# A change to a kernel

A Trainium2 kernel in raw Bass. Each change is traced through the code before it is run; then its result is given, and at the end why.

## The inputs

From the reference program:

~~~python
kernel_name = 'mk_gnn_resnorm_d2_gnn_r8_8ad2d4'
~~~

The reference program's inputs, by name, type and shape:

~~~text
x: float32 [6250, 256]
src: int32 [200000]
dst: int32 [200000]
edge_weight: float32 [200000]
L0_gnn_W: float32 [256, 256]
L1_gnn_Wp: float32 [256, 20]
L1_gnn_bp: float32 [20]
L1_gnn_gp: float32 [20]
L1_gnn_betap: float32 [20]
L1_gnn_Wk: float32 [400, 256]
L1_gnn_bk: float32 [256]
L1_gnn_gk: float32 [256]
L1_gnn_betak: float32 [256]
L1_gnn_We: float32 [512, 1]
L1_gnn_be: float32 [1]
L1_gnn_Wn: float32 [256, 256]
L1_gnn_bn: float32 [256]
L1_gnn_W_ih: float32 [768, 256]
L1_gnn_W_hh: float32 [768, 256]
L1_gnn_b_ih: float32 [768]
L1_gnn_b_hh: float32 [768]
L1_gnn_g_ln: float32 [256]
L1_gnn_beta_ln: float32 [256]
L1_gnn_Wc: float32 [512, 256]
L1_gnn_bc: float32 [256]
L1_gnn_gc: float32 [256]
L1_gnn_betac: float32 [256]
~~~

## The kernel

This version passes the check below. Parts that the changes do not touch are left out, as marked.

~~~python
from contextlib import ExitStack
import concourse.bass as bass
from concourse import mybir
P = 128
D = 256
K = 20
G = 4
GE = G * P
EPS = 1e-5
FAR = 1 << 24
MSG = D + 1
KA = K + 1
ROW = D + 1 + KA + 1
PS0, NA0 = D + 1, ROW - 1
HC = D + 1
# ... lines 16 to 19 left out
SG = 16
# ... lines 21 to 27 left out
AX_X = mybir.AxisListType.X
F32 = mybir.dt.float32
F32R = mybir.dt.float32r
I32 = mybir.dt.int32
U32 = mybir.dt.uint32
U8 = mybir.dt.uint8
ENG = mybir.EngineType
class Chain:
# ... lines 36 to 44 left out
    def loop_ended(self, start, n, per):
        assert self.taken == per, (self.taken, per)
        self.done = start + n * per
def at(a, i, n=1, step=1):
    if isinstance(i, int):
        return a[:, i * step:i * step + n]
    return a[:, bass.ds(i * step, n)]
def is_zero(i):
    return isinstance(i, int) and i == 0
def rows(a, i, n=P):
    return a[i * P:i * P + n, :] if isinstance(i, int) else a[bass.ds(i * P, n), :]
def gnn_program(nc, io, V, E, EP):
    NT = -(-V // P)
    VL = V - (NT - 1) * P
    NB = NT + NT % 2
    ET = E // EP
# ... lines 61 to 66 stand in the diff
    LO = 32
    HI = -(-(NT * P) // (BN * LO))
    BP = HI * LO
    NS = -(-((E + P * NBK) // P) // (SG * UN)) * UN
    TE = NS * SG
    BLK = E // P + 1
    MP = -(-TE // P)
    TM = MP * P
# ... lines 75 to 77 left out
    assert BP == TSR * TSC and RB * RES <= BP and NBK <= RB * RES and TE - SG >= (E + P * NBK) // P
    NA = NT * MSG
    MASKW = -(-NB * ET // 4)
    SPARE = max(MASKW, NA + G * MSG)
    assert E == EP * ET and ET == SL * SC and GP <= P and EP <= P and NB <= P
    with ExitStack() as ctx:
        def sb(name, shape, dt=F32):
            return ctx.enter_context(nc.sbuf_tensor(name, shape, dt))
        def sem(name):
            return ctx.enter_context(nc.semaphore(name))
        erec_dram = nc.dram_tensor("erec_dram", [BLK * P, 2], F32).ap()
        tile_dram = nc.dram_tensor("tile_dram", [TM], I32).ap()
        tilef_dram = nc.dram_tensor("tilef_dram", [2, TM], F32).ap()
        first_dram = nc.dram_tensor("first_dram", [2, BP], F32).ap()
        sums_of_dram = nc.dram_tensor("sums_of_dram", [BP * BN], F32).ap()
        m_dram = nc.dram_tensor("m_dram", [NT * P, KA * HC], F32).ap()
        hist_dram = nc.dram_tensor("hist_dram", [(NS - 1) * QN, 2 * MSG], F32).ap()
        rec_dram = nc.dram_tensor("rec_dram", [E + GE, 4], F32).ap()
        slot_dram = nc.dram_tensor("slot_dram", [EP, ET], F32).ap()
        msg_dram = nc.dram_tensor("msg_dram", [E + GE, MSG], F32).ap()
        tab_dram = nc.dram_tensor("tab_dram", [NT * P, ROW], F32).ap()
# ... lines 99 to 106 stand in the diff
            used = [0]
            def cut(*shape):
                n = 1
                for s in shape:
                    n *= s
                v = arena[:, used[0]:used[0] + n]
                used[0] += n
                if len(shape) == 2:
                    v = v.rearrange("p (a b) -> p a b", a=shape[0])
                if len(shape) == 3:
                    v = v.rearrange("p (a b c) -> p a b c", a=shape[0], b=shape[1])
                return v
            return cut
# ... lines 120 to 129 stand in the diff
        oh_lo, oh_hi = c(2, SC, LO), c(2, SC, HI)
        diag, per_hi, spread = c(4, HI), c(HI), c(HI, LO)
        bcnt, bend, tend, short_b, next_b, tiles_i = [c(BP) for _ in range(6)]
        tjunk = [c(BP) for _ in range(3)]
        tbk, tblock, tnode = [c(MP) for _ in range(3)]
        trow_i = c(MP).bitcast(I32)
        c = cutter(arena_n[:, 2 * NA - 2000:])
# ... lines 137 to 143 stand in the diff
        lo_f, hi_f = scan
        lohi_i = prod[0].bitcast(I32)
        recs = arena_r[0:EP, 0:4 * ET]
        erecs = arena_r[0:EP, 4 * ET:6 * ET]
        falls = erecs[:, 0:ET]
        c = cutter(arena_r)
        src_of, local_of = c(TE).bitcast(I32), c(TE)
        m_row = c(TE)[0:1].bitcast(I32)
        mark = arena_r[:, 3 * TE:]
        c = cutter(mark)
        oh_t = c(2, GE)
        c = cutter(mark)
        block_recs = c(4, P, 2)
        c = cutter(mark)
# ... lines 158 to 164 stand in the diff
        c = cutter(arena_e)
        dst_i, src_i = c(ET)[0:EP].bitcast(I32), c(ET)[0:EP].bitcast(I32)
        w_f, dloc = c(ET)[0:EP], c(ET)[0:EP]
        src_slot = c(ET)[0:EP]
        c = cutter(arena_e)
        next_slot, running = c(NT * P)[0:1], c(4)[0:1]
        some_dst, some_slot = c(ET)[0:1].bitcast(I32), c(ET)[0:1]
        slot_f = arena_e[0:EP, 0:ET]
# ... lines 173 to 184 stand in the diff
        lgm, e1, cm, cb, cx, ex_c = [c(P) for _ in range(6)]
        hrow = arena_n[:, 0:2 * NA]
        c = cutter(arena_e)
        hgb = c(2, SG, MSG + 1)
        ps_k, ps_c = c(MSG), c(MSG)
        c = cutter(arena_e)
        gln_b, bln_b, gc_b, bc_b, ctx_f, wa, wb, ya, yb, outb = [c(D) for _ in range(10)]
        xf, xr = [[c(D) for _ in range(2)] for _ in range(2)]
        cat, tr4, cat_t, rz, bias_r, brz_r, bcr_r = c(2 * D), c(4 * P), c(4 * P), c(2 * D), c(4 * D), c(2 * D), c(D)
# ... lines 194 to 214 stand in the diff
        tix = sb("tix", [P, MP])
        lo_mask, hi_mask = sb("lo_mask", [P, LO]), sb("hi_mask", [P, 4])
        digit_i, digit_f = sb("digit_i", [P, 2], I32), sb("digit_f", [P, 2])
        idxq = sb("idxq", [P, 4, G], I32)
        idxs = sb("idxs", [P, UN, SG], I32)
        sloc_i = sb("sloc_i", [P, G], I32)
        wt_b = sb("wt_b", [1, ROW])
# ... lines 222 to 227 left out
        block_of, node_of = sb("block_of", [P, MP], I32), sb("node_of", [P, MP])
# ... lines 229 to 243 left out
        pool_steps, dve_steps, act_steps = sem("pool_steps"), sem("dve_steps"), sem("act_steps")
# ... lines 245 to 247 left out
        s_map, s_mapst, s_mapld = sem("tile_map_ready"), sem("maps_stored"), sem("tile_map_loaded")
# ... lines 249 to 254 left out
        s_rowld, s_recs = sem("rows_and_left_loaded"), sem("records_loaded")
# ... lines 256 to 259 left out
        m_out = [sem(f"m_scattered{q}") for q in range(4)]
# ... lines 261 to 303 left out
        HEAD = 4
        def last_loop(engine, body, before=None, after=None):
# ... lines 306 to 309 left out
            with engine.Fori(0, pairs) as it:
# ... lines 311 to 315 left out
                after(pairs)
            for t in range(1 + 2 * pairs, NT):
# ... lines 318 to 331 stand in the diff
            return recq[:, u, :].rearrange("p (j f) -> p j f", f=4)
        def over_nodes(a):
            return a.unsqueeze(2).broadcast_to([P, G, P])
        iota_g = iota[:, :].unsqueeze(1).broadcast_to([P, G, P])
        def grouped(a):
            return a.rearrange("p (j n) -> p j n", j=G)
        def past(engine, sem, n):
            if not isinstance(n, int) or n > 0:
                engine.wait_ge(sem, n)
        def own(a):
            return a[:, 0:4 * (GE // 4 + BN)].rearrange("p (s x) -> p s x", s=ST)[:, :, 0:GE // 4].rearrange(
# ... lines 343 to 355 left out
        def earlier(it, main, n):
            g, u, _ = main
# ... lines 358 to 360 left out
        def _(sp):
            sp.dma_start(dst_i, io["dst"].rearrange("(p t) -> p t", p=EP)).then_inc(s_in, 16)
            sp.dma_start(next_i[0:EP - 1, :], io["dst"].rearrange("(p t) -> p t", p=EP)[1:EP, 0:1],
                         allow_slow_non_contiguous=True).then_inc(s_in, 16)
            sp.dma_start(src_i, io["src"].rearrange("(p t) -> p t", p=EP)).then_inc(s_in, 16)
            sp.dma_start(w_f, io["edge_weight"].rearrange("(p t) -> p t", p=EP)).then_inc(s_in, 16)
            def map_edge_tiles():
                sp.wait_ge(s_tmap, 1)
                sp.dma_start(tile_dram.rearrange("(p m) -> p m", p=P), trow_i).then_inc(s_mapst, 16)
                for i, m in enumerate((tbk, tnode)):
                    sp.dma_start(tilef_dram[i].rearrange("(p m) -> p m", p=P), m).then_inc(s_mapst, 16)
                for i, m in enumerate((tjunk[0], tend)):
                    sp.dma_start(first_dram[i:i + 1, :], m[0:1, :]).then_inc(s_mapst, 16)
                sp.wait_ge(s_mapst, 48 + 80)
                with nc.allow_non_contiguous_dma("maps turned"):
                    sp.dma_start(tile_bk[:, 0, :], tilef_dram[1, 0:TE].rearrange("(g i) -> i g", i=SG)).then_inc(s_tmapld, 16)
# ... lines 377 to 380 left out
                sp.wait_ge(s_tmapld, 16 * (BN + 2))
            for k in range(2):
# ... lines 383 to 395 stand in the diff
            sp.dma_start(erec_dram[E:BLK * P, :], no_edge[0:BLK * P - E, :]).then_inc(s_tailst, 16)
            sp.wait_ge(s_sums, 1)
            sp.dma_start(sums_of_dram.rearrange("(p c) -> p c", p=TSR), sums_of.rearrange("p c n -> p (c n)")).then_inc(s_mapst, 16)
            sp.wait_ge(s_mapst, 192)
            sp.dma_start(sums_row[:, 0, :], sums_of_dram[0:NT * P].rearrange("(t p) -> p t", p=P),
                         allow_slow_non_contiguous=True).then_inc(s_tmapld, 16)
            sp.wait_ge(s_packed, 6)
            sp.dma_start(erec_dram[0:E, :].rearrange("(p t) f -> p (t f)", p=EP), erecs).then_inc(s_recst, 16)
            sp.dma_start(rec_dram[0:E, :].rearrange("(p t) f -> p (t f)", p=EP), recs).then_inc(s_recst, 16)
            xv = x_all.rearrange("p (t c) -> p t c", c=MSG)
            sp.dma_start(xv[:, 0:NT - 1, 0:D],
                         io["x"][0:(NT - 1) * P, :].rearrange("(t p) d -> p t d", p=P)).then_inc(s_x, 16)
# ... lines 408 to 437 stand in the diff
                sp.wait_ge(n_ma, 5 * t + 3)
                sp.sem_inc(e_gate, 1)
# ... lines 440 to 450 left out
                sp.dma_start(rows(m_dram, t)[:, low:KA * HC], arena_e[:, low:KA * HC]).then_inc(n_m1, 16)
# ... lines 452 to 464 left out
            with sp.Fori(1, NT - 1) as t:
                store_m(t - 1, t)
            store_m(NT - 2, None)
            store_row(NT - 1)
# ... lines 469 to 474 stand in the diff
                sp.dma_start(hist_dram[bass.ds(g * QN, QN), :], acc[0:QN, u % 2, :]).then_inc(e_hist[u % 2], 16)
            def load_m(it):
                for u in range(UN):
                    _, row_m = nc.values_load_multi_w_load_instructions(
                        m_row[0:1, bass.ds(it * (UN * SG) + u * SG, SG)], engines=[ENG.SP], min_val=0, max_val=KM * (NBK - 1),
                        skip_runtime_bounds_check_because="the buckets are clamped to their number")
                    for s in range(ST):
                        past(sp, e_h, it * (UN * SG) + (u * SG + (s + 1) * G - SG))
                        sp.sem_inc(e_gate, 1)
                        for i in range(s * G, (s + 1) * G):
                            sp.dma_start(m_ring[0:KM, i, :], m_rows[bass.ds(row_m[i], KM), :]).then_inc(e_mld[s], 16)
# ... lines 486 to 488 left out
            with sp.Fori(1, NS // UN) as it:
# ... lines 490 to 499 left out
            for dst, name in ((gln_b, "g_ln"), (bln_b, "beta_ln"), (gc_b, "gc"), (bc_b, "betac")):
                sp.dma_start(dst, io["L1_gnn_" + name].partition_broadcast(P)).then_inc(f_w, 16)
            sp.dma_start(gk_col[:, 0, :], io["L1_gnn_gk"].rearrange("(c p) -> p c", p=P),
                         allow_slow_non_contiguous=True).then_inc(f_w, 16)
# ... lines 504 to 507 left out
            sp.dma_start(bcr_r[0:1, :], io["L1_gnn_bc"].unsqueeze(0)).then_inc(f_w, 16)
# ... lines 509 to 527 left out
        def _(pool):
            step = Chain(pool, pool_steps)
            step(nc.gpsimd.memset(ident[:, :], 0.0))
            step(nc.gpsimd.affine_select(out=ident[:, :], in_=ident[:, :], compare_op=ALU.not_equal, fill=1.0,
                                         base=0, pattern=[[-1, P]], channel_multiplier=1))
            step(nc.gpsimd.memset(before, 1.0))
            step(nc.gpsimd.affine_select(out=before, in_=before, compare_op=ALU.is_gt, fill=0.0,
                                         base=0, pattern=[[1, P]], channel_multiplier=-1))
# ... lines 536 to 541 stand in the diff
            step(nc.gpsimd.memset(minus_half[:, :], -0.5))
            step(nc.gpsimd.memset(eps_c[:, :], EPS))
            step(nc.gpsimd.iota(tix[:, :], [[1, MP]], base=0, channel_multiplier=MP,
                                allow_small_or_imprecise_dtypes=True))
            step(nc.gpsimd.iota(iota_sg[:, :], [[1, NS]], base=0, channel_multiplier=0,
                                allow_small_or_imprecise_dtypes=True))
            step(nc.gpsimd.iota(pcol[:, 0:1], [[1, 1]], base=0, channel_multiplier=1,
                                allow_small_or_imprecise_dtypes=True))
            step(nc.gpsimd.iota(pcol[:, 1:2], [[1, 1]], base=100, channel_multiplier=100,
                                allow_small_or_imprecise_dtypes=True))
            step(nc.gpsimd.iota(node6[:, :], [[BN, TSC]], base=0, channel_multiplier=BN * TSC,
                                allow_small_or_imprecise_dtypes=True))
# ... lines 554 to 556 left out
            step(nc.gpsimd.iota(own_rows(sel[:, :]), [[G, ST], [1, G], [0, BN]], base=0, channel_multiplier=0,
                                allow_small_or_imprecise_dtypes=True))
            step(nc.gpsimd.memset(n_of[:, :], 999.0))
            step(nc.gpsimd.iota(own_rows(n_of[:, :]), [[0, ST], [0, G], [1, BN]], base=0, channel_multiplier=0,
                                allow_small_or_imprecise_dtypes=True))
            step(nc.gpsimd.memset(ones[:, :], 1.0))
            nc.gpsimd.memset(gate[:, :], 0.0).then_inc(s_const, 1)
            pool.sem_inc(m_gate, HEAD)
            def count_and_place():
# ... lines 566 to 588 left out
                with pool.Fori(0, EP) as p:
# ... lines 590 to 599 left out
                    nc.gpsimd.dma_start(slot_dram[bass.ds(p, 1), :], some_slot).then_inc(s_chunkst, 16)
# ... lines 601 to 606 left out
            with pool.If(nc.values_load(moved_i[0:1, 0:1], engines=[ENG.Pool], min_val=0, max_val=E,
                                        skip_runtime_bounds_check_because="a count of edges") > 0):
                count_and_place()
                with pool.Fori(0, SL) as it:
# ... lines 611 to 621 left out
                    for i in range(SC):
                        nc.gpsimd.indirect_dma_start(
                            out=rec_dram, in_=stage[0:EP, 4 * i:4 * i + 4], in_offset=None,
                            out_offset=bass.IndirectOffsetOnAxis(ap=sidx[0:EP, i:i + 1].bitcast(U32), axis=0),
                        ).then_inc(s_scat, 16)
                        nc.gpsimd.indirect_dma_start(
                            out=erec_dram, in_=stage[0:EP, 4 * SC + 2 * i:4 * SC + 2 * i + 2], in_offset=None,
                            out_offset=bass.IndirectOffsetOnAxis(ap=sidx[0:EP, i:i + 1].bitcast(U32), axis=0),
                        ).then_inc(s_scat, 16)
                    pool.wait_ge(s_scat, 32 * SC * (it + 1))
            pool.sem_inc(s_order, 1)
            pool.wait_ge(s_tailst, 48)
            for m in range(MP):
                if m >= 4:
                    pool.wait_ge(s_tturn, m - 3)
                nc.gpsimd.indirect_dma_start(
                    out=block_recs[:, m % 4].rearrange("p e f -> p (e f)"), out_offset=None,
# ... lines 639 to 645 stand in the diff
                    nc.gpsimd.tensor_tensor(gate[:, u:u + 1], ones[:, 0:1], ones[:, 1:2], ALU.mult).then_inc(m_gate, 1)
                    for j in range(G):
                        nc.gpsimd.indirect_dma_start(
                            out=msg_dram, in_=msgs[:, u, j, :], in_offset=None,
                            out_offset=bass.IndirectOffsetOnAxis(ap=idxq[:, u, j:j + 1].bitcast(U32), axis=0),
                            bounds_check=E - 1, oob_is_err=False,
                        ).then_inc(m_out[u], 16)
# ... lines 653 to 687 left out
        def _(act):
# ... lines 689 to 691 left out
            act.dma_start(bk_b[:, :], io[L1 + "bk"].partition_broadcast(P)).then_inc(s_wt, 16)
            act.dma_start(wt_b[:, 0:D], io[L1 + "bn"].unsqueeze(0)).then_inc(s_wt, 16)
            act.dma_start(wt_b[:, D:D + 1], io[L1 + "be"].unsqueeze(0)).then_inc(s_wt, 16)
            act.dma_start(wt_b[:, PS0:PS0 + K], io[L1 + "bp"].unsqueeze(0)).then_inc(s_wt, 16)
            act.dma_start(gk_b[:, :], io[L1 + "gk"].partition_broadcast(P)).then_inc(s_wt, 16)
            for dst, name in ((betak_b, "betak"), (gp_b, "gp"), (betap_b, "betap")):
                act.dma_start(dst[:, :], io[L1 + name].partition_broadcast(P)).then_inc(s_wt, 16)
# ... lines 699 to 704 left out
            with nc.allow_non_contiguous_dma("columns of weights"):
# ... lines 706 to 708 left out
                act.dma_start(wt[:, :, ROW - 1:ROW], io[L1 + "We"][D:2 * D, :].rearrange("(c p) d -> p c d", p=P)).then_inc(s_wt, 16)
# ... lines 710 to 712 left out
            for m in range(MP):
                n = turned_tiles(m)
                act.wait_ge(s_tturn, m + 1)
                nc.scalar.activation(local_of[:, m:TE:MP], ps[:, 4 + m % 2, 0:n], ACT.Copy).then_inc(s_tloc, 1)
            act.sem_inc(m_msg, HEAD)
            def weigh(it):
                for u in range(4):
                    g, q = it * 4 + u, u % 2
                    act.wait_ge(m_oht, nth(g, HEAD))
                    nc.scalar.activation(oh_t[:, q, :], ps[:, q, :], ACT.Copy).then_inc(m_ohts, 1)
                    if not is_zero(it):
                        act.wait_ge(m_out[u], 16 * G * it)
                    for j in range(G):
                        act.wait_ge(m_x, nth(g * 4 + j))
# ... lines 727 to 733 stand in the diff
                if not is_zero(t):
                    act.wait_ge(n_m0 if u < 5 else n_m1, 16 * t)
                nc.scalar.activation(m_st[:, 2 * u:2 * u + 2, 1:HC], ps[:, 4 + u % 4, :].rearrange("p (h d) -> p h d", h=2),
# ... lines 737 to 740 left out
            def sums_rows(t):
                past(act, n_at, t)
                nc.scalar.activation(sums_sb, at(agg_all, t, D, MSG), ACT.Copy).then_inc(n_sums, 1)
# ... lines 744 to 755 left out
            def table_rows(t):
# ... lines 757 to 759 left out
                nc.scalar.activation(row, ps[:, 3, 0:ROW], ACT.Copy).then_inc(n_hv, 1)
# ... lines 761 to 783 left out
            act.wait_ge(a_add, nth(NG - 1, HEAD))
# ... lines 785 to 806 left out
            def copied(q):
# ... lines 808 to 810 left out
                nc.scalar.activation(hgb[:, u % 2, i, 0:HC], ps[:, bank_of(i), 0:HC], ACT.Copy).then_inc(e_hga, 1)
# ... lines 812 to 825 left out
            def context_rows(g):
                act.wait_ge(e_pc, (g + 1) * SG)
                past(act, e_k2, g)
                nc.scalar.activation(ps_c, ps[:, 5, 0:MSG], ACT.Copy).then_inc(e_ps, 1)
            def kron_rows(g):
                act.wait_ge(e_pk, (g + 1) * SG)
                past(act, e_k2, g)
                nc.scalar.activation(ps_k, ps[:, 4, 0:MSG], ACT.Copy).then_inc(e_ps, 1)
# ... lines 834 to 906 left out
        def _(dve):
# ... lines 908 to 910 left out
            tt, ts, stt = nc.vector.tensor_tensor, nc.vector.tensor_scalar, nc.vector.scalar_tensor_tensor
            step(nc.vector.memset(wt_b[:, NA0 - 1:NA0], 1.0))
            nc.vector.memset(wt_b[:, NA0:ROW], 0.0).then_inc(s_wzero, 1)
            dve.wait_ge(s_in, 64)
# ... lines 915 to 921 stand in the diff
                step(ts(digit_i[:, 1:2], digit_i[:, 0:1], LO - 1, None, ALU.bitwise_and))
                step(nc.vector.tensor_copy(digit_f[:, 1:2], digit_i[:, 1:2]))
                step(ts(lo_mask[:, :], iota[:, 0:LO], digit_f[:, 1:2], None, ALU.is_equal))
                step(ts(digit_i[:, 1:2], digit_i[:, 0:1], 5, None, ALU.arith_shift_right))
                step(nc.vector.tensor_copy(digit_f[:, 1:2], digit_i[:, 1:2]))
                step(ts(hi_mask[:, :], iota[:, 0:4], digit_f[:, 1:2], None, ALU.is_equal))
                step(ts(sel[:, :], sel[:, :], pcol[:, 0:1], None, ALU.is_equal))
                step(nc.vector.tensor_copy(bk_f, dst_i))
                step(ts(bk_f, bk_f, (BN - 1) / 2, 1.0 / BN, ALU.subtract, ALU.mult))
                step(ts(bk_f, bk_f, ROUND, ROUND, ALU.add, ALU.subtract))
                step(nc.vector.tensor_copy(bk_i, bk_f))
                step(ts(lohi_i, bk_i, 5, None, ALU.arith_shift_right))
# ... lines 934 to 936 left out
                def digits_of(b, q):
# ... lines 938 to 940 left out
                    tt(oh_hi[0:EP, q], at(hi_f, b, SC, SC).unsqueeze(2).broadcast_to([EP, SC, HI]),
                       iota[0:EP, 0:HI].unsqueeze(1).broadcast_to([EP, SC, HI]), ALU.is_equal).then_inc(s_lo, 1)
# ... lines 943 to 951 left out
                tt(spread, per_hi.unsqueeze(2).broadcast_to([P, HI, LO]),
                   lo_mask[:, :].unsqueeze(1).broadcast_to([P, HI, LO]), ALU.mult).then_inc(s_spread, 1)
            def map_buckets():
                dve.wait_ge(s_bsums, 1)
                tiles = tjunk[2]
# ... lines 957 to 985 left out
                nc.vector.memset(tjunk[0][:, NBK:BP], float(2 * TE)).then_inc(s_tmap, 1)
# ... lines 987 to 990 left out
            def map_slots():
# ... lines 992 to 1007 left out
                tt(sums_of[:, :, :], last_t[:, 1, :].unsqueeze(2).broadcast_to([TSR, TSC, BN]),
                   iota[0:TSR, 0:BN].unsqueeze(1).broadcast_to([TSR, TSC, BN]), ALU.add).then_inc(s_sums, 1)
# ... lines 1010 to 1013 left out
            for k, ids in enumerate((dst_i, src_i)):
                if k == 1:
                    count_buckets()
                    map_buckets()
                    dve.wait_ge(s_mapst, 48 + 80)
                    map_slots()
                step(ts(bk_i, ids, 7, None, ALU.arith_shift_right))
                step(nc.vector.tensor_copy(bk_f, bk_i))
                with dve.Fori(0, NB) as b:
                    ts(at(mask8, b, ET, ET), bk_f, at(iota[0:EP, :], b), 0.0, ALU.is_equal, ALU.add,
                       accum_out=at(cnt[0:EP, :], b)).then_inc(s_counted, 1)
                dve.wait_ge(s_totals, k + 1)
                step(nc.vector.tensor_copy(total[:, 0:NB], ps[:, 4, 0:NB]))
                step(nc.vector.memset(total[:, NB:NB + 1], 0.0))
                step(nc.vector.tensor_tensor_scan(base[:, :], ones[:, 0:NB], total[:, 0:NB], 0.0, ALU.mult, ALU.add))
# ... lines 1029 to 1057 stand in the diff
                for q in range(2):
                    m = at(mask8, it * 2 + q, ET, ET)
                    step(nc.vector.tensor_tensor_scan(scan[q], one_row, m, at(base[0:EP, :], it * 2 + q),
                                                      ALU.mult, ALU.add))
                    dve.wait_ge(s_psum, nth(it * 2 + (q - 2), HEAD))
                    tt(prod[q], scan[q], m, ALU.mult).then_inc(s_prod, 1)
            step.loop_ended(held, NB // 2, 2)
            dve.wait_ge(s_prod, NB)
            dve.wait_ge(s_psum, nth(NB - 1, HEAD))
            step(nc.vector.tensor_copy(src_slot, ps[0:EP, 0:4, :].rearrange("p b c -> p (b c)")[:, 0:ET]))
            nc.vector.memset(x_all[:, (NT - 1) * MSG:NT * MSG], 0.0).then_inc(s_tail, 1)
# ... lines 1069 to 1094 left out
            sign, size = junk[:, 0, 0:D], junk[:, 1, 0:D]
# ... lines 1096 to 1108 left out
            dve.wait_ge(s_rowld, 80)
            def local_nodes(m):
                dve.wait_ge(s_tload[m % 4], 16 * (m // 4 + 1))
                local = block_recs[:, m % 4, :, 1]
                ts(local, local, node_of[:, m:m + 1], None, ALU.subtract).then_inc(s_local, 1)
            def turned_sources(m):
                n = turned_tiles(m)
                dve.wait_ge(s_tturn, m + 1)
                nc.vector.tensor_copy(src_of[:, m:TE:MP], ps[:, 2 + m % 2, 0:n]).then_inc(s_tsrc, 1)
# ... lines 1118 to 1122 left out
            held = step.done
            def prepare_messages(it):
                step.loop(held, it, 28)
                for u in range(4):
                    g, q = it * 4 + u, u % 2
                    if not is_zero(it):
# ... lines 1129 to 1139 stand in the diff
                    step(nc.vector.tensor_copy(idxq[:, u, :], rec(u)[:, :, 3]))
                    step(nc.vector.tensor_copy(sloc_i[:, :], rec(u)[:, :, 0]))
# ... lines 1142 to 1165 stand in the diff
                    mask_pads(g + 1, (u + 1) % 4)
                    dve.wait_ge(a_sum, nth(g - 1, HEAD))
                    onehot(oh[:, 1 - q, 0:GE], msgs[:, (u + 1) % 4, :, D]).then_inc(a_oh, 1)
                    dve.wait_ge(a_sum, nth(g, HEAD))
                    dve.wait_ge(a_add, nth(g - 1, HEAD))
                    tt(at(agg_all, nt[u], D, MSG), at(agg_all, nt[u], D, MSG), ps[:, q, 0:D], ALU.add).then_inc(a_add, 1)
            step.loop_ended(held, NG // 4, 4)
# ... lines 1173 to 1176 left out
            def normalize(out, src, deviation, i):
                dve.wait_ge(deviation, i)
                step(nc.vector.reciprocal(st[:, 9:10], st[:, 8:9]))
                return ts(out, src, st[:, 6:7], st[:, 9:10], ALU.subtract, ALU.mult)
            dve.wait_ge(a_add, nth(NG - 1, HEAD))
# ... lines 1182 to 1186 left out
            def m_part(t, u):
# ... lines 1188 to 1190 left out
                move(m_st[:, 2 * u:2 * u + 2, 1:HC], ps[:, 4 + u % 4, :].rearrange("p (h d) -> p h d", h=2)).then_inc(n_md, 1)
# ... lines 1192 to 1210 left out
            def pj_rows(t, m):
# ... lines 1212 to 1224 left out
                nc.vector.tensor_copy(pj4[:, :, 0:K], pj.unsqueeze(1).broadcast_to([P, 4, K])).then_inc(n_row, 1)
# ... lines 1226 to 1244 left out
            PERN = 9
            node_stage(0, None, None)
            node_stage(1, 0, None)
            held = step.done - PERN
# ... lines 1249 to 1268 left out
            def take_indices(g, u):
                nc.vector.tensor_copy(idxs[:, u, :], every[:, bass.ds(g * SG, SG)]).then_inc(e_idx, 1)
            def onehots(g, u):
                past(dve, e_pk, (g - 3) * SG)
                tt(own(oh[:, u, :]),
                   local_of[:, bass.ds(g * SG, SG)].rearrange("p (s j) -> p s j", s=ST).unsqueeze(3).broadcast_to([P, ST, G, BN]),
                   iota[:, 0:BN].unsqueeze(1).unsqueeze(1).broadcast_to([P, ST, G, BN]), ALU.is_equal).then_inc(e_oh, 1)
            def products(q, it):
# ... lines 1277 to 1281 left out
                tt(prods[:, s % 2, :].rearrange("p (j n a) -> p j n a", j=G, n=BN),
                   feat[:, u, s * G:(s + 1) * G, PS0:PS0 + KA].unsqueeze(2).broadcast_to([P, G, BN, KA]),
                   oh[:, u, s * P:(s + 1) * P].rearrange("p (j y) -> p j y", j=G)[:, :, s * BN:(s + 1) * BN]
                   .unsqueeze(3).broadcast_to([P, G, BN, KA]), ALU.mult).then_inc(e_a, 1)
            def copied(q, j):
# ... lines 1287 to 1291 left out
                nc.vector.tensor_copy(hgb[:, u % 2, i, 0:HC], ps[:, bank_of(i), 0:HC]).then_inc(e_hg, 1)
# ... lines 1293 to 1302 left out
            def row_max(g, u):
                dve.wait_ge(e_t1, g + 1)
                nc.vector.tensor_reduce(mrow[:, u % 2:u % 2 + 1], ps[:, 6, 0:P], AX_X, ALU.min).then_inc(e_mr, 1)
# ... lines 1306 to 1313 left out
            def slot_max(g, u):
# ... lines 1315 to 1319 left out
                tt(dif[0:QN, :], new, mks[0:QN, :], ALU.subtract).then_inc(e_dif, 1)
# ... lines 1321 to 1328 left out
            def add_slots(g, b, rounds):
# ... lines 1330 to 1334 left out
                stt(out=acc[0:QN, b, MSG:2 * MSG], in0=acc[0:QN, 1 - b, MSG:2 * MSG], scalar=fack[0:QN, :],
                    in1=ps[0:QN, 7, P:P + MSG], op0=ALU.mult, op1=ALU.add).then_inc(e_acc, 1)
# ... lines 1337 to 1384 left out
            held = step.done
# ... lines 1386 to 1465 left out
            last_loop(dve, last_stage, enter, lambda n: step.loop_ended(start[0], n, 2 * PER2))
            result(NT - 1, (NT - 1) % 2)
        @block.tensor
        def _(pe):
            mm = nc.tensor.matmul
# ... lines 1471 to 1477 stand in the diff
                pe.wait_ge(s_map, k)
                mm(ps[:, 4, 0:NB], ones[0:EP, :], cnt[0:EP, :], start=True, stop=True)
                mm(ps[0:EP, 5, 0:NB], before[0:EP, 0:EP], cnt[0:EP, :], start=True, stop=True).then_inc(s_totals, 1)
            def count_digits(b, q, first=False, last=False):
                pe.wait_ge(s_lo, b + 1)
                for c in range(4):
                    ins = mm(ps[:, 6, 0:4 * HI], oh_lo[0:EP, q, 4 * c:4 * c + 4, :].rearrange("p c l -> p (c l)"),
# ... lines 1485 to 1490 left out
            with pe.Fori(1, SL // 2 - 1) as it:
# ... lines 1492 to 1503 left out
            mm(ps[:, 7, 0:1], n_of[0:1, :], ones[0:1, 0:1], start=True, stop=True).then_inc(s_bsums, 1)
# ... lines 1505 to 1521 left out
            mm(ps[:, 4, 0:1], ones[0:EP, :], moved[0:EP, :], start=True, stop=True).then_inc(s_moved, 1)
# ... lines 1523 to 1529 left out
            for m in range(MP):
# ... lines 1531 to 1533 left out
                    pe.wait_ge(s_tloc, m - 1)
                turn(ps[:, 2 + m % 2, 0:P], block_recs[:, m % 4, :, 0])
# ... lines 1536 to 1546 stand in the diff
                    for j in range(G):
                        ins = turn(ps[:, q, j * P:(j + 1) * P], oh[:, q, j * P:(j + 1) * P])
                    ins.then_inc(m_oht, 1)
# ... lines 1550 to 1556 stand in the diff
                for u in range(4):
                    g, q = it * 4 + u, u % 2
                    pe.wait_ge(a_oh, nth(g))
                    pe.wait_ge(a_add, nth(g - 2, HEAD))
                    for j in range(G):
                        ins = mm(ps[:, q, 0:D], oh[:, q, j * P:(j + 1) * P], msgs[:, u, j, 0:D],
# ... lines 1563 to 1685 left out
            def sum_slots(g, next_too):
# ... lines 1687 to 1692 left out
                mm(ps[0:QN, 7, P:P + MSG], cx[:, 0:QN], ps_c, start=True, stop=True).then_inc(e_k2, 1)
# ... lines 1694 to 1807 left out
def kernel(**inputs):
# ... lines 1809 to 1818 left out
    V, E = inputs["x"].shape[0], inputs["src"].shape[0]
# ... lines 1820 to 1823 left out
~~~

## The check

Each version is built for the chip and then run in the instruction-level simulator with its race detector on. The run must end, and the outputs must be finite and agree with the reference within bounds. A version can fail by a data race, a semaphore race, a deadlock, NaN or inf, wrong values, a read of memory that it has not written, or a refusal by the build. The simulator fills memory that was never written with NaN and refuses most reads of bytes that still belong to an earlier tile.

## Change 1, to the kernel above

~~~diff
--- before.py
+++ after.py
@@ -61,6 +61,9 @@
     NG = -(-((E + (GE - 1) * NT) // GE) // 4) * 4
     NX = NG + 4
     GP = NX // 4
+    NGM = -(-((E + (P - 1) * NT) // P) // (4 * G)) * 4
+    NCM = -(-(NGM * G) // P)
+    NXM = NCM * P
     SC = 16
     SL = ET // SC
     NBK = -(-V // BN)
@@ -99,8 +102,10 @@
         x1_dram = nc.dram_tensor("x1_dram", [NT * P, D], F32).ap()
         map_dram = nc.dram_tensor("map_dram", [4, NX], I32).ap()
         left_dram = nc.dram_tensor("left_dram", [2, NX], F32).ap()
+        block_map_dram = nc.dram_tensor("block_map_dram", [2, NXM], I32).ap()
+        block_left_dram = nc.dram_tensor("block_left_dram", [1, NXM], F32).ap()
         ps = ctx.enter_context(nc.psum_tensor("ps", [P, 8, 512], F32))
-        arena_n = sb("arena_n", [P, max(2 * NA, SPARE + P + 14 * NB + 1 + 8 * SC)])
+        arena_n = sb("arena_n", [P, max(2 * NA, SPARE + P + (6 + 2 * NCM) * NB + 1 + 8 * SC)])
         arena_r = sb("arena_r", [P, 6 * ET])
         arena_e = sb("arena_e", [P, 6 * ET])
         def cutter(arena):
@@ -120,10 +125,10 @@
         x_all, agg_all = arena_n[:, 0:NA], arena_n[:, NA:2 * NA]
         mask8 = arena_n[0:EP, 0:MASKW].bitcast(U8)
         before = arena_n[:, SPARE:SPARE + P]
-        cmp = arena_n[:, SPARE + P:SPARE + P + 4 * NB].rearrange("p (a b) -> p a b", a=4)
-        weighed = arena_n[:, SPARE + P + 4 * NB:SPARE + P + 8 * NB].rearrange("p (a b) -> p a b", a=4)
+        cmp = arena_n[:, SPARE + P:SPARE + P + NCM * NB].rearrange("p (a b) -> p a b", a=NCM)
+        weighed = arena_n[:, SPARE + P + NCM * NB:SPARE + P + 2 * NCM * NB].rearrange("p (a b) -> p a b", a=NCM)
         tail = agg_all[:, 0:G * MSG]
-        c = cutter(arena_n[:, SPARE + P + 8 * NB:])
+        c = cutter(arena_n[:, SPARE + P + 2 * NCM * NB:])
         stage, sidx_f, sidx = c(6 * SC), c(SC)[0:EP], c(SC).bitcast(I32)
         gsz, gend, short, total, gsz_i = c(NB), c(NB), c(NB), c(NB + 1), c(2, NB).bitcast(I32)
         c = cutter(arena_n[0:P, 0:MASKW])
@@ -137,7 +142,7 @@
         tile_bk, first_sg, last_t = c(2, NS)[0:SG], c(2, RB), c(2, TSC)[0:TSR]
         sums_of, node6, turn6 = c(TSC, BN)[0:TSR], c(TSC)[0:TSR], c(2, TSC)[0:TSR]
         first_i, last_i = c(RB).bitcast(I32), c(TSC)[0:TSR].bitcast(I32)
-        assert SPARE + P + 14 * NB + 1 + 8 * SC <= 2 * NA - 2000 and NA + NX * 16 <= 2 * NA - 2000
+        assert SPARE + P + (6 + 2 * NCM) * NB + 1 + 8 * SC <= 2 * NA - 2000 and NA + NGM * 16 + 2 * NXM <= 2 * NA - 2000
         c = cutter(arena_r)
         bk_i, bk_f = c(ET)[0:EP].bitcast(I32), c(ET)[0:EP]
         scan, prod = [c(ET)[0:EP] for _ in range(2)], [c(ET)[0:EP] for _ in range(2)]
@@ -158,7 +163,11 @@
         acc = c(2, 2 * MSG)
         sums_sb = mark[:, 0:D]
         assert 3 * TE + 4 * MSG <= 6 * ET
-        rec_all = agg_all[:, 0:NX * 16]
+        rec_all = agg_all[:, 0:NGM * 16]
+        block_left = agg_all[:, NGM * 16:NGM * 16 + NXM]
+        block_tile = agg_all[0:1, NGM * 16 + NXM:NGM * 16 + 2 * NXM].bitcast(I32)
+        assert NXM <= TE
+        block_row = m_row[:, 0:NXM]
         c = cutter(arena_r)
         raw_w, wih_t, wc = c(12, D), c(2 * 3 * D), c(4, D)
         whh_t = c(2 * 3 * D)
@@ -173,12 +182,12 @@
         assert NT * P + 4 + 2 * ET <= 6 * ET
         c = cutter(arena_e)
         msgs = c(4, G, MSG)
-        row_of = c(2, NX)[0:1].bitcast(I32)
-        left = c(2, NX)
+        row_of = c(NX)[0:1].bitcast(I32)
+        left = c(NX)
         w0_t, wt, tr2, row, wk = c(2 * D), c(2, ROW), c(2, D), c(ROW), c(3, 2, D)
         c = cutter(arena_e)
         m_st = c(KA, HC)
-        assert KA * HC <= 4 * G * MSG + 4 * NX
+        assert KA * HC <= 4 * G * MSG + 2 * NX + 2 * D + 2 * ROW + 2 * D
         c = cutter(arena_n)
         feat, m_ring = c(UN, SG, ROW), c(SG, HC)
         prods, prods_t = c(2, G * KM), c(2, 4 * P)
@@ -194,21 +203,22 @@
         ident = sb("ident", [P, P])
         ones = sb("ones", [P, P])
         iota = sb("iota", [P, P])
-        gidx = sb("gidx", [P, 4])
+        gidx, gidx_m = sb("gidx", [P, 4]), sb("gidx_m", [P, NCM])
         minus_half = sb("minus_half", [P, 1])
         eps_c = sb("eps_c", [P, 1])
         gate = sb("gate", [P, 6])
         cnt, base = sb("cnt", [P, NB]), sb("base", [P, NB])
-        tmap_f = sb("tmap_f", [P, 4])
-        tmap_i = sb("tmap_i", [P, 4, 4], I32)
-        left_f = sb("left_f", [P, 2, 4])
+        tmap_f = sb("tmap_f", [P, NCM])
+        tmap_i, tmap_m = sb("tmap_i", [P, 2, 4], I32), sb("tmap_m", [P, 2, NCM], I32)
+        left_f, left_m = sb("left_f", [P, 4]), sb("left_m", [P, NCM])
+        slot_end = sb("slot_end", [P, 1])
         slot128 = sb("slot128", [P, G])
         moved = sb("moved", [P, 1])
         next_i = sb("next_i", [P, 1], I32)
         falls_over = sb("falls_over", [P, 1])
         moved_i = sb("moved_i", [1, 1], I32)
         far = sb("far", [P, G])
-        tile_of = sb("tile_of", [1, 2, NX], I32)
+        tile_of = sb("tile_of", [1, NX], I32)
         recq = sb("recq", [P, 4, 16])
         oh = sb("oh", [P, 4, GE + 32])
         ohx = sb("ohx", [P, 2, GE + 32])
@@ -318,14 +328,14 @@
                 body(t, t % 2)
         def is_tile(t):
             return not isinstance(t, int) or 0 <= t < NT
-        def tiles_of(engine, order, g, n):
+        def tiles_of(engine, tiles, g, n):
             _, v = nc.values_load_multi_w_load_instructions(
-                tile_of[0:1, order, bass.ds(g, n)], engines=[engine], min_val=0, max_val=NT - 1,
+                tiles[0:1, bass.ds(g, n)], engines=[engine], min_val=0, max_val=NT - 1,
                 skip_runtime_bounds_check_because="the map is clamped to the last tile")
             return v
-        def first_rows(order, g, n):
+        def first_rows(firsts, g, n):
             _, v = nc.values_load_multi_w_load_instructions(
-                row_of[0:1, order, bass.ds(g, n)], engines=[ENG.SP], min_val=0, max_val=E,
+                firsts[0:1, bass.ds(g, n)], engines=[ENG.SP], min_val=0, max_val=E,
                 skip_runtime_bounds_check_because="the rows are clamped to the edges' number")
             return v
         def rec(u):
@@ -383,13 +393,20 @@
                 if k == 1:
                     map_edge_tiles()
                 sp.wait_ge(s_map, k + 1)
+                if k == 0:
+                    for i in range(2):
+                        sp.dma_start(block_map_dram[i].rearrange("(c p) -> p c", c=NCM), tmap_m[:, i, :],
+                                     allow_slow_non_contiguous=True).then_inc(s_mapst, 16)
+                    sp.dma_start(block_left_dram[0].rearrange("(c p) -> p c", c=NCM), left_m[:, :],
+                                 allow_slow_non_contiguous=True).then_inc(s_mapst, 16)
+                    continue
                 for i in range(2):
-                    sp.dma_start(map_dram[2 * k + i].rearrange("(c p) -> p c", c=4), tmap_i[0:GP, 2 * k + i, :],
+                    sp.dma_start(map_dram[i].rearrange("(c p) -> p c", c=4), tmap_i[0:GP, i, :],
                                  allow_slow_non_contiguous=True).then_inc(s_mapst, 16)
-                sp.dma_start(left_dram[k].rearrange("(c p) -> p c", c=4), left_f[0:GP, k, :],
+                sp.dma_start(left_dram[0].rearrange("(c p) -> p c", c=4), left_f[0:GP, :],
                              allow_slow_non_contiguous=True).then_inc(s_mapst, 16)
-                sp.wait_ge(s_mapst, 48 + 128 * k)
-                sp.dma_start(tile_of[0:1, k, :], map_dram[2 * k:2 * k + 1, :]).then_inc(s_mapld, 16)
+                sp.wait_ge(s_mapst, 176)
+                sp.dma_start(tile_of[:, :], map_dram[0:1, :]).then_inc(s_mapld, 16)
             sp.wait_ge(s_tail, 2)
             sp.dma_start(rec_dram[E:E + GE, :].rearrange("(p j) c -> p (j c)", p=P), tail[:, 0:G * 4]).then_inc(s_tailst, 16)
             sp.dma_start(msg_dram[E:E + GE, :].rearrange("(p j) c -> p (j c)", p=P), tail).then_inc(s_tailst, 16)
@@ -408,30 +425,31 @@
             sp.dma_start(xv[0:VL, NT - 1, 0:D], io["x"][(NT - 1) * P:V, :]).then_inc(s_x, 16)
             sp.wait_ge(s_order, 1)
             sp.wait_ge(s_tailst, 48)
-            sp.dma_start(m_row, tile_dram[0:TE].unsqueeze(0)).then_inc(s_rowld, 16)
-            for k in range(2):
-                sp.dma_start(row_of[:, k, :], map_dram[2 * k + 1:2 * k + 2, :]).then_inc(s_rowld, 16)
-                sp.dma_start(left[:, k, :], left_dram[k].partition_broadcast(P)).then_inc(s_rowld, 16)
+            sp.dma_start(block_row, block_map_dram[1:2, :]).then_inc(s_rowld, 16)
+            sp.dma_start(block_tile, block_map_dram[0:1, :]).then_inc(s_rowld, 16)
+            sp.dma_start(block_left, block_left_dram[0].partition_broadcast(P)).then_inc(s_rowld, 16)
+            sp.dma_start(row_of, map_dram[1:2, :]).then_inc(s_rowld, 16)
+            sp.dma_start(left, left_dram[0].partition_broadcast(P)).then_inc(s_rowld, 16)
             sp.wait_ge(s_rowld, 80)
             sp.sem_inc(s_recs, HEAD)
-            with sp.Fori(0, GP) as it:
-                start = first_rows(0, it * 4, 4)
+            with sp.Fori(0, NGM) as it:
+                start = first_rows(block_row, it * G, G)
                 sp.wait_ge(s_recs, 64 * it + HEAD)
-                for u in range(4):
-                    sp.dma_start(at(rec_all, it * 4 + u, 16, 16),
-                                 rec_dram[bass.ds(start[u], GE), :].rearrange("(p j) f -> p (j f)", p=P)
-                                 ).then_inc(s_recs, 16)
+                for j in range(G):
+                    sp.dma_start(at(rec_all, it * G + j, 4, 4),
+                                 rec_dram[bass.ds(start[j], P), :]).then_inc(s_recs, 16)
             for u in range(4):
-                sp.wait_ge(m_out[u], 16 * G * (NG // 4))
+                sp.wait_ge(m_out[u], 16 * G * (NGM // 4))
+            sp.dma_start(m_row, tile_dram[0:TE].unsqueeze(0)).then_inc(s_rowld, 16)
             def load_messages(g, start, u):
                 sp.wait_ge(a_sum, nth(g - 4, HEAD))
                 sp.dma_start(msgs[:, u].rearrange("p j c -> p (j c)"),
                              msg_dram[bass.ds(start, GE), :].rearrange("(p j) c -> p (j c)", p=P)).then_inc(a_in[u], 16)
             with sp.Fori(0, NG // 4) as it:
-                start = first_rows(1, it * 4, 4)
+                start = first_rows(row_of, it * 4, 4)
                 for u in range(4):
                     load_messages(it * 4 + u, start[u], u)
-            load_messages(NG, first_rows(1, NG, 1)[0], 0)
+            load_messages(NG, first_rows(row_of, NG, 1)[0], 0)
             m_rows = m_dram.rearrange("n (a c) -> (n a) c", c=HC)
             low = 10 * HC
             def store_m(t, node):
@@ -469,6 +487,7 @@
             store_m(NT - 1, None)
             sp.wait_ge(n_m0, 16 * NT)
             sp.wait_ge(n_m1, 16 * NT)
+            sp.wait_ge(s_rowld, 96)
             def store_sums(g, u):
                 sp.wait_ge(e_acc, g + 1)
                 sp.sem_inc(e_gate, 1)
@@ -536,6 +555,10 @@
             step(nc.gpsimd.iota(iota[:, :], [[1, P]], base=0, channel_multiplier=0,
                                 allow_small_or_imprecise_dtypes=True))
             step(nc.gpsimd.iota(gidx[0:GP, :], [[GP, 4]], base=0, channel_multiplier=1,
+                                allow_small_or_imprecise_dtypes=True))
+            step(nc.gpsimd.iota(gidx_m[:, :], [[P, NCM]], base=0, channel_multiplier=1,
+                                allow_small_or_imprecise_dtypes=True))
+            step(nc.gpsimd.iota(slot_end[:, :], [[1, 1]], base=P, channel_multiplier=P,
                                 allow_small_or_imprecise_dtypes=True))
             step(nc.gpsimd.iota(slot128[:, :], [[P, G]], base=P, channel_multiplier=G * P,
                                 allow_small_or_imprecise_dtypes=True))
@@ -639,7 +662,7 @@
                     in_=erec_dram.rearrange("(b e) f -> b (e f)", e=P),
                     in_offset=bass.IndirectOffsetOnAxis(ap=block_of[:, m:m + 1].bitcast(U32), axis=0),
                 ).then_inc(s_tload[m % 4], 16)
-            with pool.Fori(0, NG // 4) as it:
+            with pool.Fori(0, NGM // 4) as it:
                 for u in range(4):
                     pool.wait_ge(m_loc, nth(it * 4 + u))
                     pool.wait_ge(m_msg, nth((it * 4 + u) * 4 + 3, HEAD))
@@ -727,7 +750,7 @@
                         nc.scalar.activation(msgs[:, u, j, 0:D], ps[:, 2 + j, 0:D], ACT.Copy,
                                              scale=recq[:, u, 4 * j + 2:4 * j + 3]).then_inc(m_msg, 1)
             weigh(0)
-            with act.Fori(1, NG // 4) as it:
+            with act.Fori(1, NGM // 4) as it:
                 weigh(it)
             def m_part(t, u):
                 act.wait_ge(n_m, 10 * t + (u + 1))
@@ -915,7 +938,7 @@
             step(ts(bk_i, dst_i, P - 1, None, ALU.bitwise_and))
             step(nc.vector.tensor_copy(dloc, bk_i))
             dve.wait_ge(s_const, 1)
-            dve.wait_ge(pool_steps, 21)
+            dve.wait_ge(pool_steps, 23)
             def count_buckets():
                 step(nc.vector.tensor_copy(digit_f[:, 0:1], pcol[:, 0:1]))
                 step(nc.vector.tensor_copy(digit_i[:, 0:1], digit_f[:, 0:1]))
@@ -1029,29 +1052,33 @@
                 step(tt(base[:, :], base[:, :], total[:, 0:NB], ALU.subtract))
                 step(stt(out=base[0:EP, :], in0=base[0:EP, :], scalar=-1.0, in1=ps[0:EP, 5, 0:NB],
                          op0=ALU.add, op1=ALU.add))
-                step(ts(gsz_i[:, 0, :], total[:, 0:NB], float(GE - 1), None, ALU.add))
-                step(ts(gsz_i[:, 1, :], gsz_i[:, 0, :], GE.bit_length() - 1, None, ALU.arith_shift_right))
+                size, n, cols = (P, P, NCM) if k == 0 else (GE, GP, 4)
+                group_no, tiles_k, left_k = (gidx_m, tmap_m, left_m) if k == 0 else (gidx, tmap_i, left_f)
+                cmp_k, weighed_k, sum_k = cmp[0:n, 0:cols], weighed[0:n, 0:cols], tmap_f[0:n, 0:cols]
+                step(ts(gsz_i[:, 0, :], total[:, 0:NB], float(size - 1), None, ALU.add))
+                step(ts(gsz_i[:, 1, :], gsz_i[:, 0, :], size.bit_length() - 1, None, ALU.arith_shift_right))
                 step(nc.vector.tensor_copy(gsz, gsz_i[:, 1, :]))
                 step(nc.vector.tensor_tensor_scan(gend, ones[:, 0:NB], gsz, 0.0, ALU.mult, ALU.add))
-                step(tt(cmp[0:GP], gend[0:GP, :].unsqueeze(1).broadcast_to([GP, 4, NB]),
-                        gidx[0:GP, :].unsqueeze(2).broadcast_to([GP, 4, NB]), ALU.is_le))
-                step(nc.vector.tensor_reduce(tmap_f[0:GP, :], cmp[0:GP], AX_X, ALU.add))
-                step(ts(tmap_i[0:GP, 2 * k, :], tmap_f[0:GP, :], float(NT - 1), None, ALU.min))
+                step(tt(cmp_k, gend[0:n, :].unsqueeze(1).broadcast_to([n, cols, NB]),
+                        group_no[0:n, :].unsqueeze(2).broadcast_to([n, cols, NB]), ALU.is_le))
+                step(nc.vector.tensor_reduce(sum_k, cmp_k, AX_X, ALU.add))
+                step(ts(tiles_k[0:n, 0, :], sum_k, float(NT - 1), None, ALU.min))
                 def over_buckets(a):
-                    return a.unsqueeze(1).broadcast_to([GP, 4, NB])
-                step(stt(out=short, in0=gsz, scalar=-float(GE), in1=total[:, 0:NB],
+                    return a.unsqueeze(1).broadcast_to([n, cols, NB])
+                step(stt(out=short, in0=gsz, scalar=-float(size), in1=total[:, 0:NB],
                          op0=ALU.mult, op1=ALU.add))
-                step(tt(weighed[0:GP], cmp[0:GP], over_buckets(short[0:GP, :]), ALU.mult))
-                step(nc.vector.tensor_reduce(tmap_f[0:GP, :], weighed[0:GP], AX_X, ALU.add))
-                step(stt(out=tmap_f[0:GP, :], in0=gidx[0:GP, :], scalar=float(GE), in1=tmap_f[0:GP, :],
+                step(tt(weighed_k, cmp_k, over_buckets(short[0:n, :]), ALU.mult))
+                step(nc.vector.tensor_reduce(sum_k, weighed_k, AX_X, ALU.add))
+                step(stt(out=sum_k, in0=group_no[0:n, :], scalar=float(size), in1=sum_k,
                          op0=ALU.mult, op1=ALU.add))
-                step(ts(tmap_f[0:GP, :], tmap_f[0:GP, :], float(E), None, ALU.min))
-                step(nc.vector.tensor_copy(tmap_i[0:GP, 2 * k + 1, :], tmap_f[0:GP, :]))
-                step(tt(weighed[0:GP], cmp[0:GP], over_buckets(total[0:GP, 1:NB + 1]), ALU.mult))
-                step(nc.vector.tensor_reduce(left_f[0:GP, k, :], weighed[0:GP], AX_X, ALU.add))
-                step(ts(left_f[0:GP, k, :], left_f[0:GP, k, :], total[0:GP, 0:1], None, ALU.add))
-                step(tt(left_f[0:GP, k, :], left_f[0:GP, k, :], tmap_f[0:GP, :], ALU.subtract))
-                ts(left_f[0:GP, k, :], left_f[0:GP, k, :], float(P), None, ALU.mult).then_inc(s_map, 1)
+                step(ts(sum_k, sum_k, float(E), None, ALU.min))
+                step(nc.vector.tensor_copy(tiles_k[0:n, 1, :], sum_k))
+                step(tt(weighed_k, cmp_k, over_buckets(total[0:n, 1:NB + 1]), ALU.mult))
+                left_k = left_k[0:n, :]
+                step(nc.vector.tensor_reduce(left_k, weighed_k, AX_X, ALU.add))
+                step(ts(left_k, left_k, total[0:n, 0:1], None, ALU.add))
+                step(tt(left_k, left_k, sum_k, ALU.subtract))
+                ts(left_k, left_k, float(-P if k == 0 else P), None, ALU.mult).then_inc(s_map, 1)
             held = step.done
             with dve.Fori(0, NB // 2) as it:
                 step.loop(held, it, 2)
@@ -1129,11 +1156,11 @@
                         dve.wait_ge(m_out[u], 16 * G * it)
                     dve.wait_ge(m_gate, nth(g - 4, HEAD))
                     dve.wait_ge(m_oht, nth(g - 2, HEAD))
-                    dve.wait_ge(s_recs, 64 * (it + 1) + HEAD)
+                    dve.wait_ge(s_recs, 64 * (it * 4 + (u + 1)) + HEAD)
                     step(move(recq[:, u, :], at(rec_all, g, 16, 16)))
                     local, there = rec(u)[:, :, 1], rec(u)[:, :, 3]
-                    step(stt(out=local, in0=slot128[:, :], scalar=at(left[:, 0, :], g), in1=local,
-                             op0=ALU.subtract, op1=ALU.max))
+                    step(stt(out=local, in0=at(block_left, g, G, G), scalar=slot_end[:, :], in1=local,
+                             op0=ALU.add, op1=ALU.max))
                     step(ts(far[:, :], local, float(P), float(FAR), ALU.is_ge, ALU.mult))
                     step(tt(there, there, far[:, :], ALU.max))
                     onehot(oh[:, q, 0:GE], rec(u)[:, :, 1]).then_inc(m_oh, 1)
@@ -1142,24 +1169,24 @@
                     step(ts(sloc_i[:, :], sloc_i[:, :], P - 1, None, ALU.bitwise_and))
                     nc.vector.tensor_copy(msgs[:, u, :, D], sloc_i[:, :]).then_inc(m_loc, 1)
             prepare_messages(0)
-            with dve.Fori(1, NG // 4) as it:
+            with dve.Fori(1, NGM // 4) as it:
                 prepare_messages(it)
-            step.loop_ended(held, NG // 4, 28)
-            dve.wait_ge(s_recs, 64 * GP + HEAD)
+            step.loop_ended(held, NGM // 4, 28)
+            dve.wait_ge(s_recs, 64 * NGM + HEAD)
             step(nc.vector.memset(agg_all, 0.0))
             dve.wait_ge(a_in[0], 16)
             def mask_pads(g, u):
                 local = msgs[:, u, :, D]
-                step(stt(out=local, in0=slot128[:, :], scalar=at(left[:, 1, :], g), in1=local,
+                step(stt(out=local, in0=slot128[:, :], scalar=at(left, g), in1=local,
                          op0=ALU.subtract, op1=ALU.max))
             mask_pads(0, 0)
             onehot(oh[:, 0, 0:GE], msgs[:, 0, :, D]).then_inc(a_oh, 1)
             held = step.done
-            dve.wait_ge(s_mapld, 32)
+            dve.wait_ge(s_mapld, 16)
             dve.sem_inc(a_add, HEAD)
             with dve.Fori(0, NG // 4) as it:
                 step.loop(held, it, 4)
-                nt = tiles_of(ENG.DVE, 1, it * 4, 4)
+                nt = tiles_of(ENG.DVE, tile_of, it * 4, 4)
                 for u in range(4):
                     g, q = it * 4 + u, u % 2
                     dve.wait_ge(a_in[(u + 1) % 4], 16 * (it + 1 + (u == 3)))
@@ -1471,7 +1498,7 @@
             def turn(out, src):
                 return nc.tensor.transpose(out, src, ident[:, :])
             pe.wait_ge(s_const, 1)
-            pe.wait_ge(pool_steps, 21)
+            pe.wait_ge(pool_steps, 23)
             pe.sem_inc(s_psum, HEAD)
             def total_buckets(k):
                 pe.wait_ge(s_counted, NB * (k + 1))
@@ -1536,11 +1563,11 @@
                 turn(ps[:, 4 + m % 2, 0:P], block_recs[:, m % 4, :, 1]).then_inc(s_tturn, 1)
             pe.wait_ge(s_tsrc, MP)
             pe.wait_ge(s_tloc, MP)
-            pe.wait_ge(s_mapld, 32)
+            pe.wait_ge(s_rowld, 80)
             pe.wait_ge(s_x, 32)
             pe.sem_inc(m_oht, HEAD)
-            with pe.Fori(0, NG // 4) as it:
-                nt = tiles_of(ENG.PE, 0, it * 4, 4)
+            with pe.Fori(0, NGM // 4) as it:
+                nt = tiles_of(ENG.PE, block_tile, it * (4 * G), 4 * G)
                 for u in range(4):
                     g, q = it * 4 + u, u % 2
                     pe.wait_ge(m_oh, nth(g))
@@ -1550,7 +1577,7 @@
                     pe.wait_ge(m_ohts, nth(g))
                     for j in range(G):
                         pe.wait_ge(m_msg, nth((g - 1) * 4 + j, HEAD))
-                        mm(ps[:, 2 + j, 0:D], oh_t[:, q, j * P:(j + 1) * P], at(x_all, nt[u], D, MSG),
+                        mm(ps[:, 2 + j, 0:D], oh_t[:, q, j * P:(j + 1) * P], at(x_all, nt[u * G + j], D, MSG),
                            start=True, stop=True).then_inc(m_x, 1)
             pe.sem_inc(a_sum, HEAD)
             with pe.Fori(0, NG // 4) as it:
~~~

### Trace

1. Inventory, in diff order.
- New sizes NGM, NCM, NXM, and DRAM maps `block_map_dram` and `block_left_dram`.
- `cmp` and `weighed` widen to NCM columns, and the scratch after them moves.
- `rec_all` takes NGM*16 columns. `block_left` and `block_tile` follow it in `agg_all`. `block_row` shares `m_row`.
- `row_of` and `left` shrink to NX, so `w0_t`, `wt`, `tr2`, `row` and `wk` move down by 2*NX. The assert on `m_st` is relaxed.
- New SBUF tensors: `gidx_m`, `tmap_m`, `left_m`, `slot_end`. `tile_of` is halved.
- SP: map stores for k=0, row loads, per-block record loads, later `m_row` load, wait `s_rowld` 96.
- Pool: two iotas and NGM trips. ACT: NGM trips.
- DVE: map arithmetic by k, pad mask, counts. PE: `pool_steps` 23, `s_rowld` 80, sixteen tile numbers per trip.

2. `s_mapst`. For k=0, two maps and one left store give 48. `map_edge_tiles` adds five DMAs, 80, and its wait `48 + 80` is every increment issued so far. For k=1 three more give 176, matching `sp.wait_ge(s_mapst, 176)`, and the sums store gives 192. Each wait asks for the full total, so no partial DMA completion can meet it. `s_mapld` now gets one DMA, and DVE waits 16.

3. Constants. Pool gains exactly two `step` iotas before `s_const`, so 21 becomes 23 on both DVE and PE. `gidx_m` is c*P+p on all 128 partitions, and the DRAM view `(c p) -> p c` places it at the same number. `ones[0:EP, :]` as stationary operand fills 128 rows of bank 4, so `total` and `gend` are written on all n=P partitions. `size.bit_length() - 1` is 7 for 128 and 9 for 512.

4. Pad mask. For k=0 `left_m` is -P*L, where L is the number of edges left from the block's start. `slot_end` is (p+1)*P, so the sum is (p+1-L)*P. With L=5, p=4 gives 0 and keeps the local index; p=5 gives 128, marked far. With L≥128 every slot is kept. The load now uses `rec_dram[bass.ds(start[j], P), :]`, one record per partition, which agrees with this formula. The largest row is E+127, inside E+GE.

5. Record counts. Each trip of SP adds 4*16=64 to `s_recs`. DVE for g waits 64*(g+1)+HEAD: g=0 needs 68, after trip 0; the last g=NGM-1 needs 64*NGM+4, the full total. SP waits 64*it+HEAD before each trip, so an intermediate sum cannot come from a later trip. Pool, ACT, DVE and PE all run NGM//4 trips, and SP waits `16 * G * (NGM // 4)` on each `m_out[u]`, which receives 4*16 per trip.

6. Do the new loads into `agg_all` hit live data? They land above `rec_all`, possibly over `mask8`, `before`, `cmp` and `stage`. SP issues them after `s_packed` 6, `s_order` and `s_tailst` 48. The printed mask users (`src_slot` scans) precede packing, and Pool waits `32 * SC * (it + 1)` on `s_scat` before `s_order`. Pool's staging code is not printed. The top 2000 columns are protected by the assert.

7. Can `memset(agg_all)` overtake PE's reading of `block_tile`? PE reads the sixteen numbers at the head of a trip, before that trip's transposes. DVE's last trip at u=2 waits `m_oht` for g-2, which is u=0 of the same trip. PE has therefore taken its last numbers by then. `block_left` is read by DVE itself inside chained steps.

8. `m_row` over `block_row`. SP's last register load from `block_row` precedes its last record DMA, and `m_row` is loaded only after the `m_out` waits. `sp.wait_ge(s_rowld, 96)` stands before the printed user `load_m`, with five loads before it (80) and this one. PE's and DVE's waits for 80 need all five earlier loads; the sixth is issued only after message scattering, which itself depends on those waits. NXM ≤ TE is asserted.

9. Is `block_tile` wide enough? Reads reach NGM*G, and NXM rounds that up to 128s. Sixteen values per load on PE is the width SP already uses in `load_m` with SG=16. Whether PE's registers suffice beside the other values cannot be seen.

10. `m_st` is 21*257=5397 columns. `msgs` is 4112, `row_of` and `left` 2*NX. The relaxed assert admits an overlap with `w0_t`, which begins at 4112+2*NX; for NX below 643 the overlap is real, and for NX below 387 it reaches `wt`. Are `w0_t` and `wt` still read when `m_part` writes `m_st`? The lines that use them in the node stage are left out. The new bound ends exactly before `row`, which `table_rows` writes inside the loop, so it separates loop-live from staging buffers; the printed lines show no read of `w0_t` after `m_st` begins. This stays open, as the riskiest point.

11. Space. The asserts on `arena_n` depend on V and E. The new tensors total a few hundred bytes per partition, while `tile_of` shrinks.

12. Operands. `stt` with `slot_end[:, :]` is a [P,1] fp32 scalar in SBUF, and `block_left` is a [P,4] fp32 input; both start at partition 0. The matmuls write banks 2+j as before.

13. Weighing. Counts, masks and overlays close on printed lines. The riskiest new accesses are `block_tile` inside `agg_all`, closed by DVE's `m_oht` wait before the memset, and `m_st` over `w0_t`, which no printed line closes or breaks. If the latter failed, it would show as a race or wrong values. The forecast is a pass, with that reservation.

Verdict before the run: it passes the check (chance of passing: 69 in 100).

### Result

The version failed with a data race.

~~~text
RaceCondition: Single-core race (core 0)
READ(arena_e) without proper synchronization with prior op WRITE(arena_e) which is DVE instruction #5658, but this READ is only synchronized with DVE instructions through #5656.
Prior Instruction I-5351 : DVE TensorCopy wait:S[dve_steps]>=3558 out=[dt.float32@arena_e_set+5141:[[9600, 128], [1, 256]]] in=[dt.float32@bk_b_set:[[256, 128], [1, 256]]]  update:S[dve_steps]++1
Current Instruction I-7714 :  PE Matmult wait:S[n_sums_turned_sbuf]>=1 out=[dt.float32@ps_set+1024:[[4096, 128], [1, 256]]] in=[dt.float32@arena_e_set+5000:[[9600, 128], [1, 256]], dt.float32@arena_e_set+6070:[[9600, 128], [1, 128]]] start_tensor_calc=True stop_tensor_calc=False tile_size=(128, 128) tile_position=(0, 0) 
~~~

## Trying a fix

Step 10 names it: `m_st` over `w0_t`. DVE's write at 5141 is `m_st[:, 20, 1:HC]`; PE's read at 5000 is `w0_t`, with `tr2` at 6070, so NX is 444. A repair must start `w0_t` beyond 5397; a 2*NX spacer restores the old offsets, and the old bound returns.

~~~diff
--- before.py
+++ after.py
@@ -185,8 +185,9 @@
         row_of = c(NX)[0:1].bitcast(I32)
         left = c(NX)
+        c(2 * NX)
         w0_t, wt, tr2, row, wk = c(2 * D), c(2, ROW), c(2, D), c(ROW), c(3, 2, D)
         c = cutter(arena_e)
         m_st = c(KA, HC)
-        assert KA * HC <= 4 * G * MSG + 2 * NX + 2 * D + 2 * ROW + 2 * D
+        assert KA * HC <= 4 * G * MSG + 4 * NX
         c = cutter(arena_n)
         feat, m_ring = c(UN, SG, ROW), c(SG, HC)
~~~

The spacer puts `w0_t` at 5888, past the end of `m_st` at 5397, and `wk` ends at 9285 of 9600 columns, as in the passing kernel. `m_st` then covers only message, row and left columns, whose last reads come before `a_add` is full. The race lay in the node stage, so the new message stage had likely run clean; a later fault around the moved `m_row` load remains possible but unlikely. Chance of passing: 88 in 100.

The patched version passed the check.

The pass confirms that moving `w0_t` clear of `m_st` cures the fault, with no order added; the patched version was not run on a chip. It gives up the 2·NX columns that the change freed below `w0_t`. "must start `w0_t` beyond 5397" is one column too strict: `m_st` ends at 5396, so 5397 would do. "covers only message, row and left columns" is false: `m_st` also covers 397 spacer columns, which hold nothing.

## Why change 1 failed

Weights that a later matmul still reads must not share bytes with a buffer refilled before that read. Making the matmul wait for the copy would not cure this: the copy would still replace them. Before the change `4 * G * MSG + 4 * NX` was the start of `w0_t`, and the assert kept `m_st` below it.

A chip would likely be harmed too (not run): the Trainium skill's architecture page calls unsynced concurrent access to the same memory a real hazard.

The trace in hindsight. Step 10 found the place but let it go. It took the relaxed bound, which ends before `row`, as a sign that everything below `row` was staging that the loop no longer needs. That was assumed: `tr2` lies below `row` too, and the message shows the PE reading both `w0_t` and `tr2`.

The step also left the overlap conditional on "NX below 643". The printed `GP = NX // 4` and `GP <= P`, with NX a multiple of 4, bound NX by 512. So `w0_t` starts at 5136 at most, and `m_st` overlaps it for every admitted size. The old bound kept `m_st` clear of `w0_t`, a hint that its data was still needed.

Step 13 said that the "overlays close on printed lines", which is false for `m_st`. It then said that no printed line closes this place, yet forecast a pass. Its other named risk, `block_tile` under the memset, is not what the message reports, and the patched version keeps it and passes.

To carry over. When a change shrinks a buffer in an overlaid arena and loosens the assert that bounds the overlay, recompute each later buffer's start with the sizes that the other asserts allow. Treat every buffer that the old assert kept clear as live until a line shows its last read.
